# Projection phase: layer-norm statistics for chunks 8 to 24 moved from VectorE to ScalarE and GpSimd, with the chunk schedule retimed

A Trainium2 kernel in raw Bass for eight cores, reviewed for correctness before it was run.

## The reference

~~~python
import numpy as np
import jax
import jax.numpy as jnp
def _softmax(x, axis=-1):
    return jax.nn.softmax(x, axis=axis)
def _gelu(x):
    return jax.nn.gelu(x, approximate=True)
def _silu(x):
    return jax.nn.silu(x)
def _sigmoid(x):
    return jax.nn.sigmoid(x)
def _layernorm(x, axis=-1, eps=1e-5):
    m = jnp.mean(x, axis=axis, keepdims=True)
    v = jnp.var(x, axis=axis, keepdims=True)
    return (x - m) / jnp.sqrt(v + eps)
def _scatter_add(tgt, idx, src, axis=0):
    return tgt.at[idx].add(src)
def _segment_sum(src, seg, n):
    return jax.ops.segment_sum(src, seg, n)
kernel_name = 'mk_recurrent_d1_jaxref_1024_c9a68d'
def setup_inputs(seed: int = 0):
    np.random.seed(seed)
    _w = jnp.asarray
    def _L0_attn_setup():
        import jax, jax.numpy as jnp
        import numpy as np
        B, L, E, H, G, W, D = (2, 4096, 1024, 16, 2, 256, 64)
        def _rope(q, k, sin, cos):
            qe, qo = (q[..., ::2], q[..., 1::2])
            ke, ko = (k[..., ::2], k[..., 1::2])
            q_rot = jnp.concatenate([qe * cos - qo * sin, qe * sin + qo * cos], axis=-1)
            k_rot = jnp.concatenate([ke * cos - ko * sin, ke * sin + ko * cos], axis=-1)
            return (q_rot, k_rot)
        key = jax.random.key(seed)
        ks = jax.random.split(key, 8)
        kv_dim = E // (H // G)
        s = 0.02
        return {'x': jax.random.normal(ks[0], (B, L, E), jnp.float32), 'Wq1': jax.random.normal(ks[1], (E, E), jnp.float32) * s, 'Wq2': jax.random.normal(ks[2], (E, E), jnp.float32) * s, 'Wk1': jax.random.normal(ks[3], (E, kv_dim), jnp.float32) * s, 'Wk2': jax.random.normal(ks[4], (E, kv_dim), jnp.float32) * s, 'Wv': jax.random.normal(ks[5], (E, kv_dim), jnp.float32) * s, 'Wout': jax.random.normal(ks[6], (E, E), jnp.float32) * s, 'bout': jnp.zeros((E,), jnp.float32), 'lq1': jnp.full((D,), 0.1, jnp.float32), 'lk1': jnp.full((D,), 0.1, jnp.float32), 'lq2': jnp.full((D,), -0.1, jnp.float32), 'lk2': jnp.full((D,), -0.1, jnp.float32)}
    _L0_attn_in = _L0_attn_setup()
    def _L0_ffn_setup():
        import jax, jax.numpy as jnp
        import numpy as np
        DIM = 1024
        HIDDEN = 3072
        SCALE = 1.0 / 127.0
        def _dequant(w_int, dtype):
            return w_int.astype(dtype) * jnp.asarray(SCALE, dtype)
        key = jax.random.key(seed)
        k_x, k_g, k_u, k_d = jax.random.split(key, 4)
        x = jax.random.normal(k_x, (4, 2048, DIM), dtype=jnp.float32)
        w_gate = jax.random.randint(k_g, (HIDDEN, DIM), -127, 128, dtype=jnp.int32)
        w_up = jax.random.randint(k_u, (HIDDEN, DIM), -127, 128, dtype=jnp.int32)
        w_down = jax.random.randint(k_d, (DIM, HIDDEN), -127, 128, dtype=jnp.int32)
        return {'x': x, 'w_gate': w_gate, 'w_up': w_up, 'w_down': w_down}
    _L0_ffn_in = _L0_ffn_setup()
    _d = {
        "L0_attn_x": _L0_attn_in["x"],
        "L0_attn_Wq1": _L0_attn_in["Wq1"],
        "L0_attn_Wq2": _L0_attn_in["Wq2"],
        "L0_attn_Wk1": _L0_attn_in["Wk1"],
        "L0_attn_Wk2": _L0_attn_in["Wk2"],
        "L0_attn_Wv": _L0_attn_in["Wv"],
        "L0_attn_Wout": _L0_attn_in["Wout"],
        "L0_attn_bout": _L0_attn_in["bout"],
        "L0_attn_lq1": _L0_attn_in["lq1"],
        "L0_attn_lk1": _L0_attn_in["lk1"],
        "L0_attn_lq2": _L0_attn_in["lq2"],
        "L0_attn_lk2": _L0_attn_in["lk2"],
        "L0_ffn_w_gate": _L0_ffn_in["w_gate"],
        "L0_ffn_w_up": _L0_ffn_in["w_up"],
        "L0_ffn_w_down": _L0_ffn_in["w_down"],
    }
    _x0 = _d["L0_attn_x"]
    _d["L0_attn_x"] = jax.random.normal(jax.random.fold_in(jax.random.key(seed), 1), (2, 16384, 1024), dtype=_x0.dtype)
    del _x0
    return _d
def reference(L0_attn_x, L0_attn_Wq1, L0_attn_Wq2, L0_attn_Wk1, L0_attn_Wk2, L0_attn_Wv, L0_attn_Wout, L0_attn_bout, L0_attn_lq1, L0_attn_lk1, L0_attn_lq2, L0_attn_lk2, L0_ffn_w_gate, L0_ffn_w_up, L0_ffn_w_down):
    def _L0_attn_ref(x, Wq1, Wq2, Wk1, Wk2, Wv, Wout, bout, lq1, lk1, lq2, lk2):
        import jax, jax.numpy as jnp
        import numpy as np
        B, L, E, H, G, W, D = (2, 4096, 1024, 16, 2, 256, 64)
        def _rope(q, k, sin, cos):
            qe, qo = (q[..., ::2], q[..., 1::2])
            ke, ko = (k[..., ::2], k[..., 1::2])
            q_rot = jnp.concatenate([qe * cos - qo * sin, qe * sin + qo * cos], axis=-1)
            k_rot = jnp.concatenate([ke * cos - ko * sin, ke * sin + ko * cos], axis=-1)
            return (q_rot, k_rot)
        Bx, Lx, _ = x.shape
        lambda_init = 0.8
        q1 = (x @ Wq1).reshape(Bx, Lx, H, D).transpose(0, 2, 1, 3)
        q2 = (x @ Wq2).reshape(Bx, Lx, H, D).transpose(0, 2, 1, 3)
        k1 = (x @ Wk1).reshape(Bx, Lx, G, D).transpose(0, 2, 1, 3)
        k2 = (x @ Wk2).reshape(Bx, Lx, G, D).transpose(0, 2, 1, 3)
        v = (x @ Wv).reshape(Bx, Lx, G, D).transpose(0, 2, 1, 3)
        pos = jnp.arange(Lx, dtype=jnp.float32)[:, None]
        div = jnp.exp(jnp.arange(0, D, 2, dtype=jnp.float32) * (-np.log(10000.0) / D))
        sin = jnp.sin(pos * div)[None, None]
        cos = jnp.cos(pos * div)[None, None]
        q1, k1 = _rope(q1, k1, sin, cos)
        q2, k2 = _rope(q2, k2, sin, cos)
        lam = jnp.clip(jnp.exp(lq1 @ lk1) - jnp.exp(lq2 @ lk2) + lambda_init, 0.1, 0.9)
        gidx = jnp.arange(H) % G
        k1h, k2h, vh = (k1[:, gidx], k2[:, gidx], v[:, gidx])
        nw = (Lx - W) // (W // 2) + 1
        idx = jnp.arange(nw)[:, None] * (W // 2) + jnp.arange(W)[None, :]
        def win(t):
            return t[:, :, idx, :]
        scale = 1.0 / np.sqrt(D)
        def attn(qw, kw, vw):
            sc = jnp.einsum('bhnqd,bhnkd->bhnqk', qw, kw) * scale
            p = jax.nn.softmax(sc, axis=-1)
            return jnp.einsum('bhnqk,bhnkd->bhnqd', p, vw)
        a1 = attn(win(q1), win(k1h), win(vh))
        a2 = attn(win(q2), win(k2h), win(vh))
        a = a1 - lam * a2
        a = a.reshape(Bx, H, nw * W, D).transpose(0, 2, 1, 3).reshape(Bx, nw * W, E)
        a = a[:, :Lx]
        return a @ Wout + bout
    def _L0_ffn_ref(x, w_gate, w_up, w_down):
        import jax, jax.numpy as jnp
        import numpy as np
        DIM = 1024
        HIDDEN = 3072
        SCALE = 1.0 / 127.0
        def _dequant(w_int, dtype):
            return w_int.astype(dtype) * jnp.asarray(SCALE, dtype)
        wg = _dequant(w_gate, x.dtype)
        wu = _dequant(w_up, x.dtype)
        wd = _dequant(w_down, x.dtype)
        gate = jnp.einsum('bsd,hd->bsh', x, wg)
        up = jnp.einsum('bsd,hd->bsh', x, wu)
        h = jax.nn.silu(gate) * up
        return jnp.einsum('bsh,dh->bsd', h, wd)
    x = L0_attn_x
    xn = _layernorm(x, axis=-1)
    s = _L0_attn_ref(xn, L0_attn_Wq1, L0_attn_Wq2, L0_attn_Wk1, L0_attn_Wk2, L0_attn_Wv, L0_attn_Wout, L0_attn_bout, L0_attn_lq1, L0_attn_lk1, L0_attn_lq2, L0_attn_lk2)
    g = _silu(_L0_ffn_ref(xn, L0_ffn_w_gate, L0_ffn_w_up, L0_ffn_w_down))
    x = x + s * g
    return x
~~~

## The kernel before

This version passed the check below.

Parts that the change does not touch are left out, as marked.

~~~python
import numpy as np
from contextlib import ExitStack
import concourse.bass as bass
import concourse.mybir as mybir
from concourse.bass_utils import run_bass_kernel_spmd
F32 = mybir.dt.float32
BF16 = mybir.dt.bfloat16
I32 = mybir.dt.int32
AF = mybir.ActivationFunctionType
ALU = mybir.AluOpType
AX = mybir.AxisListType
B, L, E, H, G, W, D = 2, 16384, 1024, 16, 2, 256, 64
HID = 3072
NCORE = 8
QPC = 4096
NW = 16
AW = 2176
ACH = AW // 128
HT = 512
NH = QPC // HT
NGRP = NH // 2
EPS = 1e-5
INV127 = 1.0 / 127.0
C_GATE = 0.5 * INV127
C_DOWN = 0.25 * INV127 ** 3
TB = [(0, 512), (512, 512), (1024, 512), (1536, 512), (2048, 128)]
NTB = len(TB)
NCK = ACH + 8
NPS = 8
PAIRS = [(0, p) for p in range(5)] + [(1, p) for p in range(5)]
PAIRS += [(tb, p) for p in range(5, 9) for tb in (0, 1)]
PAIRS += [(tb, p) for tb in (2, 4, 3) for p in range(9)]
NPP = len(PAIRS)
assert NPP % 2 == 1
IDX = {pair: pp for pp, pair in enumerate(PAIRS)}
ORDER = [*range(12), 16, 17, 18, 19, 12, 13, 14, 15, 20, 21, 22, 23, 24]
SLOT = dict(zip(range(4, NCK), [1, 3, 4, 4, 8, 9, 10, 11, 13, 14, 15, 16, 19, 21, 23, 25, 26, 36, 38, 40, 42]))
NEED = [max(ORDER.index(c) for c in range(t0 // 128, (t0 + tn) // 128)) + 1 for t0, tn in TB]
WQ_AT = {1: 3, 4: 4, 6: 5, 8: 6, 10: 7}
VALUES_AT = {16: 0, 18: 1, 26: 2, 35: 4, 44: 3}
VALUE_ORDER = list(VALUES_AT.values())
EVICT_V_AFTER = {14: 0, 15: 1, 19: 2, 20: 4}
STORE_Q_AT = {10: (0, 0), 11: (1, 0), 18: (0, 1), 19: (1, 1), 24: (2, 0), 28: (2, 1), 33: (4, 0), 37: (4, 1), 42: (3, 0)}
CAST_WD_AT = {7: 0, 12: 1, 17: 2, 22: 3, 27: 4, 31: 5, 35: 6}
NWB = 3
NWD = 3
def by_step(f, items):
    at = {}
    for i in items:
        at.setdefault(f(i), []).append(i)
    return at
XT_AT = by_step(lambda i: SLOT[i], range(4, NCK))
STATS_AT = by_step(lambda i: i - 5 if i < 8 else SLOT[i] - 4, range(5, NCK))
SHIFT_AT = by_step(lambda i: i - 4 if i < 8 else SLOT[i] - 3, range(5, NCK))
LOADX_AT = by_step(lambda i: max(SLOT[i - 4] - 1, 0), range(8, NCK))
NM = 48
ND = 16
SPG = NM + ND
NST = SPG * NGRP
NU = 256
NJ = 8 * NH
NEND = NST + 3
NA = 3
NG = 6
NX = 4
NPT = 44
UNITS = []
for _s in range(NST):
    _u = sum(map(len, UNITS))
    UNITS.append(list(range(_u, min(_u + (2 if NM <= _s < SPG else 1), NU))))
assert sum(map(len, UNITS)) == NU
STEP_OF = {u: s for s, us in enumerate(UNITS) for u in us}
def _core_tables(qq):
    inv = np.exp(np.arange(0, D, 2, dtype=np.float64) * (-np.log(10000.0) / D))
    pos = (2048 * qq + np.arange(AW, dtype=np.float64))[None, :]
    ang = np.tile(inv, 4)[:, None] * pos
    return np.cos(ang).astype(np.float32), np.sin(ang).astype(np.float32)
def is_m(s):
    return s < NST and s % SPG < NM
def m_index(s):
    return (s // SPG) * NM + s % SPG
# ... lines 82 to 89 left out
def combine_step(u):
    r = recip_step(u // 2)
    return r + 2 if u % 2 and not NM <= r + 1 <= SPG + 1 else r + 1
def value_step(qd):
    return combine_step(4 * qd + 3) + 2
RECIP_AT = by_step(recip_step, range(NU // 2))
COMBINE_AT = by_step(combine_step, range(NU))
VALUE_AT = {value_step(qd): qd for qd in range(NU // 4)}
OUT_STEP = []
for _j in range(NJ):
    OUT_STEP.append(max(d_step(_j), value_step(8 * (_j // 8) + 7) + 1, OUT_STEP[-1] + 1 if _j else 0))
OUT_AT = {s: j for j, s in enumerate(OUT_STEP)}
assert len(VALUE_AT) == NU // 4 and max(OUT_STEP) < NST
EARLY_AT = {4 + 5 * c: c for c in range(8)}
XN_AT = {NM + c: c for c in range(8)}
LATE_AT = {SPG * g + 45 + 2 * c: 8 * g + c for g in range(1, NGRP - 1) for c in range(8)}
XLOAD_AT = {**EARLY_AT, **LATE_AT}
STAT_AT = {**{s + 3: c for s, c in EARLY_AT.items()}, **{s + 1: c for s, c in LATE_AT.items()}}
NORM_AT = {**{s + 4: c for s, c in EARLY_AT.items()}, **{s + 2: c for s, c in LATE_AT.items()}}
TURN_AT = by_step(combine_step, range(NPT))
SHARED = []
for _s in range(NEND):
    SHARED += [("tr", u) for u in TURN_AT.get(_s, [])]
    SHARED += [("op", OUT_AT[_s])] if _s in OUT_AT else []
    SHARED += [("av", VALUE_AT[_s])] if _s in VALUE_AT else []
DOWN_TILE = [ct if half % 2 == 0 else 7 - ct for half in range(NH) for ct in range(8)]
LOADS = []
BUF_OF = []
# ... lines 118 to 120 left out
for _d, _ct in enumerate(DOWN_TILE):
    if _ct in _held:
        _b = _held.index(_ct)
    else:
        _b = _last.index(min(_last)) if None not in _held else _held.index(None)
        LOADS.append((_d, _b, _last[_b]))
        _held[_b] = _ct
# ... lines 128 to 130 left out
LOAD_AT = {}
for _d, _b, _free in LOADS:
    LOAD_AT.setdefault(d_step(_free) + 1 if _free >= 0 else 24 + 6 * _b, []).append((_d, _b, _free))
TURN = {use: n for n, use in enumerate(SHARED)}
Q_AT = {STEP_OF[16 * (b - 2) + 8] + 2: b for b in range(2, ACH)}
def build_nc():
    nc = bass.Bass("TRN2", target_bir_lowering=False)
    ap = lambda name, shape, dt, kind: nc.dram_tensor(name, shape, dt, kind=kind).ap()
# ... lines 139 to 157 left out
    with ExitStack() as ctx:
        sb = lambda n, s, d: ctx.enter_context(nc.sbuf_tensor(n, s, d))
        mksem = lambda n: ctx.enter_context(nc.semaphore(n))
        ident_sb = sb("ident_sb", [128, 128], BF16)
        zbias = sb("zbias", [128, 1], F32)
        epsb = sb("epsb", [128, 1], F32)
        mhalf = sb("mhalf", [128, 1], F32)
        bcol = sb("bcol", [128, 8], F32)
        lamt = sb("lamt", [128, 8], F32)
# ... lines 167 to 184 left out
        def load_q(e, b):
            for part in range(2):
                e.wait_ge(s_qs[min(b // 4, NTB - 1)][part], 16 * 2)
            for hh in range(2):
                for half in range(2):
                    r0 = hh * 64 + half * 32
                    e.dma_start(out=q_sb[b % 2][r0:r0 + 32].rearrange("p i b s t -> p i (b s t)"),
                                in_=scr_q[b, half].rearrange("(i h r) x -> h r i x", i=2, h=2)[hh]
                                ).then_inc(s_qb[b % 2], 16)
        s_lv = mksem("s_lv")
        s_lm = mksem("s_lm")
        s_lr = mksem("s_lr")
        s_lb = mksem("s_lb")
        s_le = mksem("s_le")
        s_lc = mksem("s_lc")
        s_bo = mksem("s_bo")
        s_xa = [mksem(f"s_xa{i}") for i in range(4)]
        s_tab = [mksem(f"s_tab{i}") for i in range(NTB)]
        s_wk = mksem("s_wk")
        s_wks = mksem("s_wks")
        s_wq = [mksem(f"s_wq{i}") for i in range(NPS)]
        s_wv = mksem("s_wv")
        s_ast = mksem("s_ast")
        s_amv = mksem("s_amv")
        s_ave = mksem("s_ave")
        s_ars = mksem("s_ars")
        s_abi = mksem("s_abi")
        s_axe = mksem("s_axe")
        s_axt = mksem("s_axt")
        s_axv = mksem("s_axv")
        s_pj = mksem("s_pj")
        s_r1 = mksem("s_r1")
        s_r2 = mksem("s_r2")
        s_q1 = mksem("s_q1")
        s_q2 = mksem("s_q2")
        s_pv = mksem("s_pv")
        s_vv = mksem("s_vv")
        with ExitStack() as c1:
            sb1 = lambda n, s, d: c1.enter_context(nc.sbuf_tensor(n, s, d))
            ps1 = lambda n, s, d: c1.enter_context(nc.psum_tensor(n, s, d))
            rst = [[sb1(f"rst{i}{h}", [128, 4, NPS, 128], BF16) for h in range(2)] for i in range(2)]
            rst += [rst[0], rst[1], [sb1(f"rst4{h}", [128, 1, NPS, 128], BF16) for h in range(2)]]
            kst = [sb1(f"kst{h}", [128, AW], BF16) for h in range(2)]
            ones1 = sb1("ones1", [1, 128], F32)
            wk_sb = sb1("wk_sb", [128, 8, 256], BF16)
            wv_sb = sb1("wv_sb", [128, 8, 128], BF16)
            wq_sb = sb1("wq_sb", [128, NPS, 8, 256], BF16)
            cos_sb = [sb1(f"cos_sb{i}", [128, TB[i][1]], F32) for i in range(NTB)]
            sin_sb = [sb1(f"sin_sb{i}", [128, TB[i][1]], F32) for i in range(NTB)]
            xa_f32 = [sb1(f"xa_f32_{i}", [128, E], F32) for i in range(4)]
            xa_tm = [sb1(f"xa_tm{i}", [128, E], BF16) for i in range(2)]
            xna_fm = [sb1(f"xna_fm{i}", [128, 8, 512], BF16) for i in range(3)]
            xna_fm += [xna_fm[0], sb1("xna_fm4", [128, 8, 128], BF16)]
            rt = [sb1(f"rt{i}", [128, 512], F32) for i in range(4)]
            bnb = sb1("bnb", [128, 2, 12], F32)
            mvb = sb1("mvb", [128, NCK, 2], F32)
            ve = sb1("ve", [128, NCK], F32)
            rstd = sb1("rstd", [128, NCK], F32)
            abias = sb1("abias", [128, NCK], F32)
            lv_sb = sb1("lv_sb", [1, 256], F32)
            dots = sb1("dots", [1, 130], F32)
            bo_sb = sb1("bo_sb", [128, 8], F32)
            ps_e, ps_o, ps_x = [None] * 2, [None] * 2, [None] * 2
            ps_e[1] = ps1("ps_e1", [128, 512], F32)
            ps_x[1] = ps1("ps_x1", [128, 8, 128], BF16)
            ps_e[0] = ps1("ps_e0", [128, 512], F32)
            ps_o[1] = ps1("ps_o1", [128, 512], F32)
            ps_x[0] = ps1("ps_x0", [128, 8, 128], BF16)
            ps_o[0] = ps1("ps_o0", [128, 512], F32)
            ps_v = ps1("ps_v", [128, 512], F32)
            ps_lam = ps1("ps_lam", [128, 2], F32)
            def chunk_src(i):
                c = ORDER[i]
                if c < ACH:
                    return x_attn[c * 128:(c + 1) * 128, :]
                return x_ffn[(c - ACH) * 128:(c - ACH + 1) * 128, :]
            def chunk_dst(i):
                c = ORDER[i]
                j = c % 4 if c < ACH else c - ACH
                buf = xna_fm[c // 4] if c < ACH else xn_fm
                return buf[:, :, j * 128:j * 128 + 128]
            def project_gpsimd(e):
                e.dma_start(out=ident_sb[:], in_=iden).then_inc(s_iden, 16)
                def load_wq(t):
                    e.dma_start(out=wq_sb[:, t].rearrange("p k n -> p (k n)"),
                                in_=wq_f[t * 128:(t + 1) * 128, :]).then_inc(s_wq[t], 16)
                def rsqrt(i):
                    e.wait_ge(s_amv, i + 1)
                    e.tensor_tensor(ve[:, i:i + 1], mvb[:, i, 1:2], epsb[:], ALU.add).then_inc(s_ave, 1)
                    e.wait_ge(s_ave, i + 1)
                    e.tensor_tensor(rstd[:, i:i + 1], ve[:, i:i + 1], mhalf[:],
                                    ALU.pow).then_inc(s_ars, 1)
                e.wait_ge(s_const, 1)
                rsqrt(0)
                e.dma_start(out=wk_sb[:].rearrange("p k n -> p (k n)"), in_=wk_f).then_inc(s_wk, 16)
                rsqrt(1)
                rsqrt(2)
                load_wq(0)
                rsqrt(3)
                load_wq(1)
                rsqrt(4)
                load_wq(2)
                for pp in range(NPP):
                    tb, p = PAIRS[pp]
                    t0, tn = TB[tb]
                    if pp in WQ_AT:
                        load_wq(WQ_AT[pp])
                    if pp == 5:
                        e.dma_start(out=wv_sb[:].rearrange("p k n -> p (k n)"), in_=wv_f).then_inc(s_wv, 16)
                    if pp == 9:
                        e.wait_ge(s_bo, 16)
                        e.tensor_scalar(bcol[:], bo_sb[:], C_DOWN, None, ALU.mult).then_inc(s_bc, 1)
                    if pp in CAST_WD_AT:
                        cast_wd(e, CAST_WD_AT[pp])
                    if pp in (39, 41, 43):
                        m = (pp - 39) // 2
                        e.dma_start(out=wgut[m][:].rearrange("p k n -> p (k n)"),
                                    in_=wgu_i[m * 128:(m + 1) * 128, :]).then_inc(s_cv[m], 16)
                    if p == 0:
                        d1, d2 = kst[0][:, t0:t0 + tn], kst[1][:, t0:t0 + tn]
                        cut = lambda a: a[:, 0:tn]
                    else:
                        d1 = rst[tb][0][:, 0:tn // 128, p - 1, :]
                        d2 = rst[tb][1][:, 0:tn // 128, p - 1, :]
                        cut = lambda a: a[:, 0:tn].rearrange("p (j t) -> p j t", t=128)
                        if tb in (2, 3) and p % 4 == 1:
                            e.wait_ge(s_qs[tb - 2][p // 4], 16 * 2)
                    e.wait_ge(s_r1, pp + 1)
                    e.tensor_tensor(d1, cut(rt[0]), cut(rt[1]), ALU.subtract).then_inc(s_q1, 1)
                    e.wait_ge(s_r2, pp + 1)
                    e.tensor_tensor(d2, cut(rt[2]), cut(rt[3]), ALU.add).then_inc(s_q2, 1)
                    for i in STATS_AT.get(pp, []):
                        rsqrt(i)
            def project_sync(e):
                def load_x(i):
                    if i >= 4:
                        e.wait_ge(s_axe, i - 3)
                    e.dma_start(out=xa_f32[i % 4][:], in_=chunk_src(i)).then_inc(s_xa[i % 4], 16)
                def load_tab(tb):
                    t0, tn = TB[tb]
                    e.dma_start(out=cos_sb[tb][:], in_=tcos[:, t0:t0 + tn]).then_inc(s_tab[tb], 16)
                    e.dma_start(out=sin_sb[tb][:], in_=tsin[:, t0:t0 + tn]).then_inc(s_tab[tb], 16)
                def store_q(tb, part):
                    b0, n = TB[tb][0] // 128, TB[tb][1] // 128
                    e.wait_ge(s_q1, IDX[tb, 4 * part + 4] + 1)
                    e.wait_ge(s_q2, IDX[tb, 4 * part + 4] + 1)
                    for half in range(2):
                        e.dma_start(out=scr_q[b0:b0 + n, half].rearrange("j r (a t) -> r j a t", t=128)
                                    [:, :, 4 * part:4 * part + 4],
                                    in_=rst[tb][half][:, 0:n, 4 * part:4 * part + 4, :]).then_inc(s_qs[tb][part], 16)
                def copy_k(part, t0, t1, last):
                    e.wait_ge(s_q1, last + 1)
                    e.wait_ge(s_q2, last + 1)
                    for half in range(2):
                        for i in range(4):
                            br, g = divmod(i, 2)
                            r0 = g * 64 + half * 32
                            e.dma_start(out=k_sb[br][r0:r0 + 32, t0:t1],
                                        in_=kst[half][32 * i:32 * i + 32, t0:t1]).then_inc(s_kc[part], 16)
                for i in range(4):
                    load_x(i)
# ... lines 346 to 351 left out
                for pp in range(NPP):
                    for i in LOADX_AT.get(pp, []):
                        load_x(i)
                    if pp in (9, 11, 22):
# ... lines 356 to 370 left out
            def project_tensor(e):
# ... lines 372 to 380 left out
                def pair(pp):
# ... lines 382 to 392 left out
                    for half, ps in ((0, ps_e), (1, ps_o)):
                        for k in range(8):
                            w = wk_sb[:, k, half * 128:half * 128 + 128] if p == 0 else \
                                wq_sb[:, p - 1, k, half * 128:half * 128 + 128]
                            ins = e.matmul(ps[pp % 2][:, 0:tn], w, xna_fm[tb][:, k, 0:tn],
# ... lines 398 to 400 left out
                def values(tb):
                    vi = VALUE_ORDER.index(tb)
                    if vi == 0:
                        e.wait_ge(s_wv, 16)
                    else:
                        e.wait_ge(s_vv, vi)
                    nj = TB[tb][1] // 128
# ... lines 408 to 417 left out
                for pp in range(NPP):
                    pair(pp)
                    for i in XT_AT.get(pp, []):
                        transposes(i)
                    if pp in VALUES_AT:
                        values(VALUES_AT[pp])
                    if pp == 16:
                        e.wait_ge(s_lr, 1)
                        e.matmul(ps_lam[:], ones1[:], dots[:, 128:130],
                                 start=True, stop=True).then_inc(s_lb, 1)
            def project_vector(e):
                def stats(i):
                    buf = xa_f32[i % 4]
                    e.wait_ge(s_xa[i % 4], 16 * (i // 4 + 1))
                    e.bn_stats(bnb[:, i % 2, 0:6], buf[:, 0:512])
                    e.bn_stats(bnb[:, i % 2, 6:12], buf[:, 512:1024]).then_inc(s_ast, 1)
                    e.wait_ge(s_ast, i + 1)
                    e.bn_aggr(mvb[:, i, :], bnb[:, i % 2, :]).then_inc(s_amv, 1)
                def shift(i):
                    e.wait_ge(s_ars, i + 1)
                    e.scalar_tensor_tensor(abias[:, i:i + 1], mvb[:, i, 0:1], -1.0, rstd[:, i:i + 1],
                                           ALU.mult, ALU.mult).then_inc(s_abi, 1)
                def rope(pp):
                    tb, p = PAIRS[pp]
# ... lines 442 to 448 left out
                    pe, po = ps_e[pp % 2][:, 0:tn], ps_o[pp % 2][:, 0:tn]
                    e.tensor_tensor(rt[0][:, 0:tn], pe, cs, ALU.mult)
                    e.tensor_tensor(rt[1][:, 0:tn], po, sn, ALU.mult).then_inc(s_r1, 1)
                    if pp >= 1:
                        e.wait_ge(s_q2, pp)
                    e.tensor_tensor(rt[2][:, 0:tn], pe, sn, ALU.mult)
                    e.tensor_tensor(rt[3][:, 0:tn], po, cs, ALU.mult).then_inc(s_r2, 1)
                e.memset(zbias[:], 0.0)
                e.memset(epsb[:], EPS)
                e.memset(mhalf[:], -0.5)
                e.memset(lamc[:], 1.0)
                e.memset(ones1[:], 1.0).then_inc(s_const, 1)
# ... lines 461 to 471 left out
                e.wait_ge(s_wk, 16)
                e.tensor_scalar(wk_sb[:], wk_sb[:], 0.125, None, ALU.mult).then_inc(s_wks, 1)
                evict_x(3)
                stats(4)
                shift(4)
                for pp in range(NPP):
                    rope(pp)
                    for i in SHIFT_AT.get(pp, []):
                        shift(i)
                    for i in STATS_AT.get(pp, []):
                        stats(i)
                    if pp == 7:
                        e.wait_ge(s_lv, 16)
                        e.tensor_tensor(dots[:, 0:64], lv_sb[:, 0:64], lv_sb[:, 64:128], ALU.mult)
                        e.tensor_tensor(dots[:, 64:128], lv_sb[:, 128:192], lv_sb[:, 192:256],
                                        ALU.mult).then_inc(s_lm, 1)
                        e.wait_ge(s_lm, 1)
                        e.tensor_reduce(dots[:, 128:129], dots[:, 0:64], AX.X, ALU.add)
                        e.tensor_reduce(dots[:, 129:130], dots[:, 64:128], AX.X, ALU.add).then_inc(s_lr, 1)
                    if pp == 22:
                        e.wait_ge(s_le, 1)
                        e.tensor_tensor(lamt[:, 4:5], lamt[:, 2:3], lamt[:, 3:4],
                                        ALU.subtract).then_inc(s_lc, 1)
                        e.wait_ge(s_lc, 1)
                        e.tensor_scalar(lamt[:, 5:6], lamt[:, 4:5], 0.8, None, ALU.add).then_inc(s_lc, 1)
                        e.wait_ge(s_lc, 2)
                        e.tensor_scalar(lamt[:, 6:7], lamt[:, 5:6], 0.1, 0.9,
                                        ALU.max, ALU.min).then_inc(s_lc, 1)
                        e.wait_ge(s_lc, 3)
                        for i in range(4):
                            ins = e.tensor_scalar(lamc[:, 2 * i + 1:2 * i + 2], lamt[:, 6:7], -1.0, None,
                                                  ALU.mult)
                            if i == 3:
                                ins.then_inc(s_lamc, 1)
            def project_scalar(e):
                def normalise(i):
                    e.wait_ge(s_xa[i % 4], 16 * (i // 4 + 1))
                    e.wait_ge(s_abi, i + 1)
                    if i >= 2:
                        e.wait_ge(s_axt, i - 1)
                    e.activation(xa_tm[i % 2][:], xa_f32[i % 4][:], AF.Identity,
                                 bias=abias[:, i:i + 1], scale=rstd[:, i:i + 1]).then_inc(s_axe, 1)
                def evict_x(i):
                    e.wait_ge(s_axt, i + 1)
                    e.activation(chunk_dst(i), ps_x[i % 2][:], AF.Identity,
                                 bias=zbias[:], scale=1.0).then_inc(s_axv, 1)
                def evict_v(tb):
                    b0, n = TB[tb][0] // 128, TB[tb][1] // 128
                    e.wait_ge(s_pv, VALUE_ORDER.index(tb) + 1)
                    e.activation(v_tm[:, b0:b0 + n, :].rearrange("p j d -> p (j d)"),
                                 ps_v[:, 0:n * 128], AF.Identity, bias=zbias[:], scale=1.0).then_inc(s_vv, 1)
                e.wait_ge(s_const, 1)
                for i in range(NCK + 1):
                    if i < NCK:
                        normalise(i)
                    if i - 1 >= 4 and i != 8:
                        evict_x(i - 1)
                    if i == 7:
                        evict_x(7)
                    if i - 1 in EVICT_V_AFTER:
                        evict_v(EVICT_V_AFTER[i - 1])
                    if i - 1 == 14:
                        e.wait_ge(s_lb, 1)
                        e.activation(lamt[:, 2:4], ps_lam[:], AF.Exp,
                                     bias=zbias[:], scale=1.0).then_inc(s_le, 1)
                evict_v(3)
        s_w = [mksem(f"s_w{i}") for i in range(NWB)]
        s_cs = [mksem(f"s_cs{i}") for i in range(NWB)]
        s_wd = [mksem(f"s_wd{i}") for i in range(NWD)]
        s_wo = mksem("s_wo")
        s_x = mksem("s_x")
        s_xw = [mksem(f"s_xw{i}") for i in range(NX)]
        s_out = [mksem(f"s_out{i}") for i in range(NX)]
        s_st = mksem("s_st")
        s_mv = mksem("s_mv")
        s_ve = mksem("s_ve")
        s_rd = mksem("s_rd")
        s_bi = mksem("s_bi")
        s_xe = mksem("s_xe")
        s_xs = mksem("s_xs")
        s_xv = mksem("s_xv")
        s_ga = mksem("s_ga")
        s_up = mksem("s_up")
        s_th = mksem("s_th")
        s_u = mksem("s_u")
        s_h = mksem("s_h")
        s_s = mksem("s_s")
# ... lines 559 to 573 left out
        with ExitStack() as c2:
            sb2 = lambda n, s, d: c2.enter_context(nc.sbuf_tensor(n, s, d))
            ps2 = lambda n, s, d: c2.enter_context(nc.psum_tensor(n, s, d))
# ... lines 577 to 610 left out
            def main_gpsimd(e):
# ... lines 612 to 616 left out
                def rsqrt(c):
                    e.wait_ge(s_mv, c + 1)
                    e.tensor_tensor(ve2[:], mvb2[:, 1:2], epsb[:], ALU.add).then_inc(s_ve, 1)
                    e.wait_ge(s_ve, c + 1)
                    if c >= 1:
                        e.wait_ge(s_xe, c)
                    e.tensor_tensor(rstd2[:], ve2[:], mhalf[:], ALU.pow).then_inc(s_rd, 1)
                def signs(v):
                    e.wait_ge(s_rz, v + 1)
                    if v == 0:
                        e.wait_ge(s_lamc, 1)
                    e.tensor_tensor(rl[:, v % 4, :], rz[:, v % 4, :], lamc[:], ALU.mult).then_inc(s_rl, 1)
                def scale(u):
                    e.wait_ge(s_rl, u // 2 + 1)
                    i = 4 * (u % 2)
                    p4 = p_sb[u % 4][:].rearrange("p h b k -> p (h b) k")
                    e.tensor_tensor(p4, p4, rl[:, (u // 2) % 4, i:i + 4].unsqueeze(2).to_broadcast([128, 4, 256]),
                                    ALU.mult).then_inc(s_sc, 1)
                def add_x(j):
                    e.wait_ge(s_pr, j + 1)
                    e.wait_ge(s_xw[j % NX], 16 * (j // NX + 1))
                    e.tensor_tensor(xw[j % NX][:], xw[j % NX][:], g_sb[j % NG][:], ALU.add).then_inc(s_os, 1)
                e.wait_ge(s_vv, NTB)
                for s in range(NEND):
# ... lines 641 to 647 left out
                    if s in (11, 17, 23, 29):
                        k = (s - 11) // 3
                        e.dma_start(out=wout_sb[:, k:k + 2, :],
                                    in_=wout[128 * k:128 * k + 256, :].rearrange("(k p) n -> p k n", p=128)
                                    ).then_inc(s_wo, 16)
                    for v in RECIP_AT.get(s, []):
                        signs(v)
                        scale(2 * v)
                        scale(2 * v + 1)
                    if s in STAT_AT:
                        rsqrt(STAT_AT[s])
                    if s - 1 in OUT_AT and s < NST:
                        add_x(OUT_AT[s - 1])
            def main_sync(e):
# ... lines 662 to 699 left out
                def store(j):
                    if j == NJ - 1:
                        e.wait_ge(s_ol, 1)
                    else:
                        e.wait_ge(s_os, j + 1)
                    e.dma_start(out=tile_rows(out, j), in_=xw[j % NX][:]).then_inc(s_out[j % NX], 16)
                e.wait_ge(s_vv, NTB)
                for s in range(NEND):
# ... lines 708 to 711 left out
                    if s == 14:
                        for i in range(2):
                            e.wait_ge(s_qs[3][i], 16 * 2)
                        for j in range(NX):
                            load_xw(j)
                    for u in COMBINE_AT.get(s - 1, []):
                        if u >= NPT:
                            transpose_d(u)
                    for dd, b, free in LOAD_AT.get(s, []):
                        load_down(dd, b, free)
                    if s in Q_AT:
# ... lines 723 to 747 left out
            def main_tensor(e):
                def scores(u):
# ... lines 750 to 752 left out
                    if u == 0:
                        e.wait_ge(s_r2, NPP - 1)
                        e.wait_ge(s_axv, NCK)
                    if u == 1:
                        e.wait_ge(s_r2, NPP)
# ... lines 758 to 772 left out
                def bank_free(use):
# ... lines 774 to 779 left out
                    elif r % 2 == 0:
                        e.wait_ge(s_u, m_step(grp * NM + r // 2) + 1)
                    else:
                        e.wait_ge(s_h, grp * NM + r // 2 + 1)
                def gate(i):
# ... lines 785 to 843 left out
                def values(qd):
# ... lines 845 to 847 left out
                    if 4 * qd < NPT:
                        e.wait_ge(s_te, 4 * qd + 4)
                    else:
                        for c in range(4):
                            e.wait_ge(s_dt[c], 16 * (qd + 1 - NPT // 4))
# ... lines 853 to 871 left out
                for s in range(NST):
# ... lines 873 to 875 left out
                    if is_m(s):
                        gate(m_index(s))
                    else:
                        down(d_index(s), 0)
                    if len(us) == 2:
                        scores(us[1])
                    if is_m(s):
                        up(m_index(s))
                    else:
                        down(d_index(s), 1)
                    for u in TURN_AT.get(s, []):
                        transpose_u(u)
                    if s in OUT_AT:
# ... lines 889 to 891 left out
            def main_vector(e):
# ... lines 893 to 902 left out
                def combine(u):
# ... lines 904 to 908 left out
                    e.tensor_tensor(d_sb[u % 4][:], p_sb[u % 4][:, :, 0, :], p_sb[u % 4][:, :, 1, :],
                                    ALU.add).then_inc(s_A, 1)
                def gate_out(j):
                    e.wait_ge(s_ow, j + 1)
# ... lines 913 to 916 left out
                    e.scalar_tensor_tensor(g, ps_m[TURN["op", j] % 2][:], bcol[:, DOWN_TILE[j]:DOWN_TILE[j] + 1], g,
                                           ALU.add, ALU.mult).then_inc(s_pr, 1)
                def add_last(j):
                    e.wait_ge(s_pr, j + 1)
                    e.wait_ge(s_xw[j % NX], 16 * (j // NX + 1))
                    e.tensor_tensor(xw[j % NX][:], xw[j % NX][:], g_sb[j % NG][:], ALU.add).then_inc(s_ol, 1)
                def gate_in(s):
                    e.wait_ge(s_th, s + 1)
                    if is_m(s):
# ... lines 926 to 928 left out
                        e.scalar_tensor_tensor(u_sb[i % 2][:], tnh[s % 2][:], 1.0, ps_f[gate_use(i) % 3][:],
                                               ALU.add, ALU.mult).then_inc(s_u, 1)
                    else:
                        dd = d_index(s)
                        if dd >= NG:
                            e.wait_ge(s_os, dd - NG + 1)
                        e.scalar_tensor_tensor(g_sb[dd % NG][:], tnh[s % 2][:], 1.0,
                                               ps_f[down_use(dd) % 3][:], ALU.add, ALU.mult).then_inc(s_u, 1)
                def hidden(i):
                    e.wait_ge(s_up, i + 1)
                    e.wait_ge(s_u, m_step(i) + 1)
                    e.tensor_tensor(half_of(h_sb[:, i % NM // 2, :], i % 2), ps_f[(gate_use(i) + 1) % 3][:],
                                    u_sb[i % 2][:], ALU.mult).then_inc(s_h, 1)
                e.wait_ge(s_q2, NPP)
                e.wait_ge(s_vv, NTB)
                for s in range(NEND):
                    us = UNITS[s] if s < NST else []
                    if len(us) == 2:
                        for u in COMBINE_AT.get(s, []):
                            combine(u)
                    if us:
# ... lines 950 to 954 left out
                    if s in NORM_AT:
                        c = NORM_AT[s]
                        e.wait_ge(s_rd, c + 1)
                        e.scalar_tensor_tensor(abias2[:], mvb2[:, 0:1], -1.0, rstd2[:],
                                               ALU.mult, ALU.mult).then_inc(s_bi, 1)
                    if s - 1 in LATE_AT:
                        e.wait_ge(s_x, 16 * (LATE_AT[s - 1] + 1))
                        e.bn_stats(bnb2[:, 0:6], xc[:, 0:512])
                        e.bn_stats(bnb2[:, 6:12], xc[:, 512:1024]).then_inc(s_st, 1)
                    for v in RECIP_AT.get(s, []):
                        recips(v)
                    if len(us) == 2:
                        maxima(us[1])
                    else:
                        for u in COMBINE_AT.get(s, []):
                            combine(u)
                    if s - 2 in EARLY_AT:
# ... lines 972 to 982 left out
            def main_scalar(e):
                def exps(u, h):
# ... lines 985 to 987 left out
                    for p in range(2):
                        i = 2 * h + p
                        zi = 4 * (u % 2) + i
                        ins = e.activation(p_sb[u % 4][:, h, p, :], ps_s[(2 * u + h) % 3][:, p, :], AF.Exp,
                                           bias=negm[:, u % 4, i:i + 1], scale=1.0,
                                           accum_out=zs[:, (u // 2) % 4, zi:zi + 1])
                        if p == 1:
                            ins.then_inc(s_p, 1)
                def evict_a(qd):
# ... lines 997 to 1001 left out
                    e.activation(a_sb[hh % NA][:, 4 * ch:4 * ch + 4, tt * 128:(tt + 1) * 128],
                                 ps_m[TURN["av", qd] % 2][:].rearrange("p (c t) -> p c t", t=128),
                                 AF.Identity, bias=zbias[:], scale=C_DOWN).then_inc(s_ae, 1)
                def evict_t(u):
                    qd, c = divmod(u, 4)
# ... lines 1007 to 1009 left out
                    e.activation(dT_sb[qd % 2][:, c].rearrange("p b t -> p (b t)"),
                                 ps_m[TURN["tr", u] % 2][:].bitcast(BF16)[:, 0:512], AF.Identity,
                                 bias=zbias[:], scale=1.0).then_inc(s_te, 1)
                def normalise(c):
                    e.wait_ge(s_bi, c + 1)
                    if 1 <= c <= 8:
                        e.wait_ge(s_xs, 16 * c)
                    elif c > 8:
                        e.wait_ge(s_xv, 16 * c)
                    e.activation(xn_tm[:], xc[:], AF.Identity,
                                 bias=abias2[:], scale=rstd2[:]).then_inc(s_xe, 1)
                def tanh(s):
                    e.wait_ge(s_ga, s + 1)
                    if s >= 2:
                        e.wait_ge(s_u, s - 1)
                    use = gate_use(m_index(s)) if is_m(s) else down_use(d_index(s))
                    e.activation(tnh[s % 2][:], ps_f[use % 3][:], AF.Tanh, bias=zbias[:],
                                 scale=C_GATE if is_m(s) else C_DOWN).then_inc(s_th, 1)
                e.wait_ge(s_q2, NPP)
                for s in range(NST):
# ... lines 1030 to 1040 left out
                    if us:
                        exps(us[-1], 1)
                    for u in TURN_AT.get(s, []):
                        evict_t(u)
            with nc.Block("all") as blk:
# ... lines 1046 to 1066 left out
_BUILD_CACHE = {}
# ... lines 1068 to 1073 left out
def make_in_maps(x, wq1, wq2, wk1, wk2, wv_, wout_, bout_, lvec, wg, wu, wd):
    iden = np.eye(128, dtype=np.float32)
    tiles = lambda w: w.reshape(24, 128, 8, 128).transpose(0, 3, 2, 1).reshape(24 * 128, 1024)
    wgu = np.ascontiguousarray(np.concatenate([tiles(wg), tiles(wu)], axis=1))
    wdt = np.ascontiguousarray(wd.T.reshape(24, 128, 8, 128).transpose(2, 1, 0, 3).reshape(8 * 128, HID))
# ... lines 1079 to 1120 left out
~~~

## The change

The change takes load off VectorE in the projection phase. From chunk 8 on, ScalarE measures each chunk with two accumulating activations: one gives minus the mean, the other gives the summed squared deviation. GpSimd turns these into `rstd` and `abias`, so `normalise` no longer waits for `bn_stats`, `bn_aggr` and `shift`. The transposes, value projection and PSUM evictions are moved to later steps to fit the new pace.

~~~diff
--- before.py
+++ after.py
@@ -33,14 +33,14 @@
 NPP = len(PAIRS)
 assert NPP % 2 == 1
 IDX = {pair: pp for pp, pair in enumerate(PAIRS)}
 ORDER = [*range(12), 16, 17, 18, 19, 12, 13, 14, 15, 20, 21, 22, 23, 24]
-SLOT = dict(zip(range(4, NCK), [1, 3, 4, 4, 8, 9, 10, 11, 13, 14, 15, 16, 19, 21, 23, 25, 26, 36, 38, 40, 42]))
+SLOT = dict(zip(range(4, NCK), [1, 3, 4, 4, 8, 10, 12, 14, 15, 16, 18, 19, 20, 22, 23, 25, 26, 36, 38, 40, 42]))
 NEED = [max(ORDER.index(c) for c in range(t0 // 128, (t0 + tn) // 128)) + 1 for t0, tn in TB]
 WQ_AT = {1: 3, 4: 4, 6: 5, 8: 6, 10: 7}
-VALUES_AT = {16: 0, 18: 1, 26: 2, 35: 4, 44: 3}
+VALUES_AT = {16: 0, 20: 1, 26: 2, 35: 4, 44: 3}
 VALUE_ORDER = list(VALUES_AT.values())
-EVICT_V_AFTER = {14: 0, 15: 1, 19: 2, 20: 4}
+EVICT_V_AFTER = {14: 0, 16: 1, 19: 2, 20: 4}
 STORE_Q_AT = {10: (0, 0), 11: (1, 0), 18: (0, 1), 19: (1, 1), 24: (2, 0), 28: (2, 1), 33: (4, 0), 37: (4, 1), 42: (3, 0)}
 CAST_WD_AT = {7: 0, 12: 1, 17: 2, 22: 3, 27: 4, 31: 5, 35: 6}
 NWB = 3
 NWD = 3
@@ -49,10 +49,11 @@
     for i in items:
         at.setdefault(f(i), []).append(i)
     return at
 XT_AT = by_step(lambda i: SLOT[i], range(4, NCK))
-STATS_AT = by_step(lambda i: i - 5 if i < 8 else SLOT[i] - 4, range(5, NCK))
-SHIFT_AT = by_step(lambda i: i - 4 if i < 8 else SLOT[i] - 3, range(5, NCK))
+STATS_AT = by_step(lambda i: i - 5, range(5, 8))
+SHIFT_AT = by_step(lambda i: i - 4, range(5, 8))
+SCALE_AT = by_step(lambda i: SLOT[i - 3] + 1, range(8, NCK))
 LOADX_AT = by_step(lambda i: max(SLOT[i - 4] - 1, 0), range(8, NCK))
 NM = 48
 ND = 16
 SPG = NM + ND
@@ -208,8 +209,11 @@
         s_amv = mksem("s_amv")
         s_ave = mksem("s_ave")
         s_ars = mksem("s_ars")
         s_abi = mksem("s_abi")
+        s_am = mksem("s_am")
+        s_aq = mksem("s_aq")
+        s_ab2 = mksem("s_ab2")
         s_axe = mksem("s_axe")
         s_axt = mksem("s_axt")
         s_axv = mksem("s_axv")
         s_pj = mksem("s_pj")
@@ -240,8 +244,11 @@
             mvb = sb1("mvb", [128, NCK, 2], F32)
             ve = sb1("ve", [128, NCK], F32)
             rstd = sb1("rstd", [128, NCK], F32)
             abias = sb1("abias", [128, NCK], F32)
+            amean = sb1("amean", [128, NCK], F32)
+            asq = sb1("asq", [128, NCK], F32)
+            junk = sb1("junk", [128, E], BF16)
             lv_sb = sb1("lv_sb", [1, 256], F32)
             dots = sb1("dots", [1, 130], F32)
             bo_sb = sb1("bo_sb", [128, 8], F32)
             ps_e, ps_o, ps_x = [None] * 2, [None] * 2, [None] * 2
@@ -273,8 +280,16 @@
                     e.tensor_tensor(ve[:, i:i + 1], mvb[:, i, 1:2], epsb[:], ALU.add).then_inc(s_ave, 1)
                     e.wait_ge(s_ave, i + 1)
                     e.tensor_tensor(rstd[:, i:i + 1], ve[:, i:i + 1], mhalf[:],
                                     ALU.pow).then_inc(s_ars, 1)
+                def scale_shift(i):
+                    e.wait_ge(s_aq, i - 7)
+                    e.tensor_scalar(ve[:, i:i + 1], asq[:, i:i + 1], 1.0 / E, EPS, ALU.mult, ALU.add).then_inc(s_ave, 1)
+                    e.wait_ge(s_ave, i + 1)
+                    e.tensor_tensor(rstd[:, i:i + 1], ve[:, i:i + 1], mhalf[:], ALU.pow).then_inc(s_ars, 1)
+                    e.wait_ge(s_ars, i + 1)
+                    e.tensor_tensor(abias[:, i:i + 1], amean[:, i:i + 1], rstd[:, i:i + 1],
+                                    ALU.mult).then_inc(s_ab2, 1)
                 e.wait_ge(s_const, 1)
                 rsqrt(0)
                 e.dma_start(out=wk_sb[:].rearrange("p k n -> p (k n)"), in_=wk_f).then_inc(s_wk, 16)
                 rsqrt(1)
@@ -314,8 +329,10 @@
                     e.wait_ge(s_r2, pp + 1)
                     e.tensor_tensor(d2, cut(rt[2]), cut(rt[3]), ALU.add).then_inc(s_q2, 1)
                     for i in STATS_AT.get(pp, []):
                         rsqrt(i)
+                    for i in SCALE_AT.get(pp, []):
+                        scale_shift(i)
             def project_sync(e):
                 def load_x(i):
                     if i >= 4:
                         e.wait_ge(s_axe, i - 3)
@@ -505,9 +522,12 @@
                                 ins.then_inc(s_lamc, 1)
             def project_scalar(e):
                 def normalise(i):
                     e.wait_ge(s_xa[i % 4], 16 * (i // 4 + 1))
-                    e.wait_ge(s_abi, i + 1)
+                    if i < 8:
+                        e.wait_ge(s_abi, i + 1)
+                    else:
+                        e.wait_ge(s_ab2, i - 7)
                     if i >= 2:
                         e.wait_ge(s_axt, i - 1)
                     e.activation(xa_tm[i % 2][:], xa_f32[i % 4][:], AF.Identity,
                                  bias=abias[:, i:i + 1], scale=rstd[:, i:i + 1]).then_inc(s_axe, 1)
@@ -519,16 +539,25 @@
                     b0, n = TB[tb][0] // 128, TB[tb][1] // 128
                     e.wait_ge(s_pv, VALUE_ORDER.index(tb) + 1)
                     e.activation(v_tm[:, b0:b0 + n, :].rearrange("p j d -> p (j d)"),
                                  ps_v[:, 0:n * 128], AF.Identity, bias=zbias[:], scale=1.0).then_inc(s_vv, 1)
+                def measure(i):
+                    e.wait_ge(s_xa[i % 4], 16 * (i // 4 + 1))
+                    e.activation(junk[:], xa_f32[i % 4][:], AF.Identity, bias=zbias[:], scale=-1.0 / E,
+                                 accum_out=amean[:, i:i + 1]).then_inc(s_am, 1)
+                    e.wait_ge(s_am, i - 7)
+                    e.activation(junk[:], xa_f32[i % 4][:], AF.Square, bias=amean[:, i:i + 1], scale=1.0,
+                                 accum_out=asq[:, i:i + 1]).then_inc(s_aq, 1)
                 e.wait_ge(s_const, 1)
                 for i in range(NCK + 1):
                     if i < NCK:
                         normalise(i)
                     if i - 1 >= 4 and i != 8:
                         evict_x(i - 1)
                     if i == 7:
                         evict_x(7)
+                    if 8 <= i + 2 < NCK:
+                        measure(i + 2)
                     if i - 1 in EVICT_V_AFTER:
                         evict_v(EVICT_V_AFTER[i - 1])
                     if i - 1 == 14:
                         e.wait_ge(s_lb, 1)
~~~

## The check

The check is the build for the chip, then a run in the instruction-level simulator with its race detector on. The run must end, and the outputs must be finite and agree with the reference within bounds. The ways it can end:

A. it passes
B. a data race: two accesses to the same memory (SBUF, PSUM or DRAM) that nothing orders, a PSUM bank conflict among them
C. a semaphore race: a wait that different increments can meet, or an increment or clear that is not ordered with a wait and can change what the wait sees
D. deadlock or hang: instructions wait on each other for ever, whether the build finds the cycle, the simulator stops, or the run times out
E. NaN or inf turns up in an output or on the way
F. wrong values: finite, but they differ from the reference by more than the check allows
G. a read of memory that was never written or still holds another tile's data, or an access out of bounds
H. the build refuses the kernel: no space, an operand or instruction that the hardware rules do not allow, or a check of the builder such as low-precision accumulation
I. the chip stops the program with an error

## The review, before the run

**Arithmetic.** The first activation sums `-x/E`, so `amean` is minus the mean. `Square` with `bias=amean` sums `(x-mean)^2`. `asq/E + EPS` to the power -0.5 is `rstd`, and `amean*rstd` is the shift. This matches the population variance that `bn_aggr` gave. The accumulators are fp32; only the discarded stream is bf16. Safe.

**Counts.** `measure` runs for 8..24 in iterations 6..22. It gives 17 increments each on `s_am` and `s_aq`, and `scale_shift` gives 17 on `s_ab2`. The waits use `i - 7`, which is 1 to 17. `s_ave` and `s_ars` go on from 8, with waits `i + 1`. VectorE keeps `stats` and `shift` for 0..7, so `s_abi` ends at 8, and only `i < 8` waits on it. Each semaphore has one producer engine.

**Cross-engine data.**
- `asq` and `amean` are read after `s_aq`; `amean` was written earlier on the same engine.
- `rstd` is read by ScalarE after `s_ab2`, and the `abias` op itself waited on `s_ars`.
- The bias read of `amean` in `Square` is guarded by `e.wait_ge(s_am, i - 7)`.
- `xa_f32[i % 4]` is reloaded only after `s_axe >= i - 3`. `measure` precedes `normalise` of the same chunk on ScalarE, so that wait covers it.

**Deadlock.** `SCALE_AT` puts chunks 8..24 at pairs 4, 5, 5, 9, 11, 13, 15, 16, 17, 19, 20, 21, 23, 24, 26, 27, 37.
- At pair 4, GpSimd waits for `measure(8)`, which needs transposes(5) at pair 3.
- At pair 21 it waits for `measure(19)`, which follows `evict_x(16)` at pair 20 and precedes `evict_v(1)`.
- At pair 37 it waits for `measure(24)`, behind `evict_v(4)` (pair 35) and transposes(21) (pair 36).

TensorE can reach each of these from rope work already finished. The matching loads sit at SyncE steps `SLOT[i-4]-1`, behind normalises already issued. No cycle found.

**Reuse of `xna_fm[0]` and `ps_v`.** Chunk 12 (i=16) is transposed after pair 20, behind the tile-0 pairs and `values(0)` at 16. `VALUE_ORDER` is still 0, 1, 2, 4, 3, and the evictions follow it.

**Space.** The additions are about 2.3 KB per partition. Adding up the visible tensors and the likely outer ones gives near 212.7 KB against about 212,800 bytes. It seems to fit, with little room.

**Least trusted place: `junk`.** Every `measure` writes the one buffer `junk[:]` twice. Within one call, the `s_am` wait orders the two writes. Between most calls, nothing does. Take iterations 7 and 8:
- Iteration 7 ends with `measure(9)`, whose `Square` writes `junk` and increments `s_aq` to 2.
- Iteration 8 runs `normalise(8)`, skips the evict because of `i != 8`, then `measure(10)` writes `junk` again.
- The waits in between are `s_xa`, `s_ab2 >= 1` (which covers `measure(8)` only), `s_axt >= 7`, and the load of chunk 10, gated by `s_axe >= 7`. None implies `s_aq >= 2`.

Most later trips are alike. `normalise(i)` proves `measure(i)`, while the previous writer is `measure(i+1)`. `evict_x(i-1)` proves only `normalise(i-1)`, which was issued before that writer. The long way through GpSimd, VectorE and TensorE takes about five pairs, and `SLOT` mostly advances by one or two.

The order therefore rests on ScalarE program order alone. The Trainium skill (ScalarE: Activation LUTs) says back-to-back ACTIVATEs overlap by about 93 ns. The older code does not lean on program order: `bnb` rotates with `i % 2` although VectorE alone touches it. A detector that orders same-engine accesses only through semaphores reports a write-after-write. If it accepts in-order writes from one engine, the version passes. A wait `s_aq >= i - 8` at the head of `measure`, or separate scratch buffers with such a wait, would close it.

Chances: A 33%, B 48%, C 2%, D 5%, E 1%, F 3%, G 1%, H 6%, I 1%.
Forecast: B

## The result

The version failed with a data race.

~~~text
RaceCondition: Single-core race (core 0)
WRITE(junk) without proper synchronization with prior op WRITE(junk) which is Activation instruction #16, but this WRITE is only synchronized with Activation instructions through #15.
Prior Instruction I-16172 : ACT Activation out=[dt.bfloat16@junk_set:[[1024, 128], [1, 1024]], dt.float32@asq_set+9:[[25, 128], [1, 1]]] in=[dt.float32@xa_f32_1_set:[[1024, 128], [1, 1024]], dt.float32@amean_set+9:[[25, 128], [1, 1]], 1, 0] func=ActivationFunctionType.Square  update:S[s_aq]++1
Current Instruction I-16178 : ACT Activation out=[dt.bfloat16@junk_set:[[1024, 128], [1, 1024]], dt.float32@amean_set+10:[[25, 128], [1, 1]]] in=[dt.float32@xa_f32_2_set:[[1024, 128], [1, 1024]], dt.float32@zbias_set:[[1, 128], [1, 1]], -0.0009765625, 0] func=ActivationFunctionType.Identity  update:S[s_am]++1
~~~

## The repair

A later version passed the same check. Against the failing version:

~~~diff
--- before.py
+++ after.py
@@ -536,18 +536,20 @@
                     e.activation(chunk_dst(i), ps_x[i % 2][:], AF.Identity,
                                  bias=zbias[:], scale=1.0).then_inc(s_axv, 1)
                 def evict_v(tb):
                     b0, n = TB[tb][0] // 128, TB[tb][1] // 128
                     e.wait_ge(s_pv, VALUE_ORDER.index(tb) + 1)
                     e.activation(v_tm[:, b0:b0 + n, :].rearrange("p j d -> p (j d)"),
                                  ps_v[:, 0:n * 128], AF.Identity, bias=zbias[:], scale=1.0).then_inc(s_vv, 1)
                 def measure(i):
                     e.wait_ge(s_xa[i % 4], 16 * (i // 4 + 1))
+                    if i > 8:
+                        e.wait_ge(s_aq, i - 8)
                     e.activation(junk[:], xa_f32[i % 4][:], AF.Identity, bias=zbias[:], scale=-1.0 / E,
                                  accum_out=amean[:, i:i + 1]).then_inc(s_am, 1)
                     e.wait_ge(s_am, i - 7)
                     e.activation(junk[:], xa_f32[i % 4][:], AF.Square, bias=amean[:, i:i + 1], scale=1.0,
                                  accum_out=asq[:, i:i + 1]).then_inc(s_aq, 1)
                 e.wait_ge(s_const, 1)
                 for i in range(NCK + 1):
                     if i < NCK:
                         normalise(i)
~~~

## Why

**The lines.** `measure(i)` issues two ACTIVATEs on ScalarE. The first writes `junk[:]` and `amean[:, i:i + 1]`, and the second writes `junk[:]` and `asq[:, i:i + 1]`. There is one `junk` buffer for all seventeen chunks.

Inside one call, `e.wait_ge(s_am, i - 7)` orders the two writes. At the start of a call, the only wait is `e.wait_ge(s_xa[i % 4], 16 * (i // 4 + 1))`, which concerns the input load. It says nothing about the previous call's `Square`.

**Matching the message.** The prior instruction writes `asq_set+9` and reads `xa_f32_1`, so it is the `Square` of `measure(9)`. The current one writes `amean_set+10`, reads `xa_f32_2` and has scale -0.0009765625, which is -1/1024. It is the first activation of `measure(10)`.

Counting `project_scalar` from 1 gives the same numbers:
- Iterations 0 to 4 issue `normalise` only, #1 to #5.
- Iteration 5 issues `normalise(5)` and `evict_x(4)`, #6 and #7.
- Iteration 6 issues `normalise(6)`, `evict_x(5)` and `measure(8)`, #8 to #11.
- Iteration 7 issues `normalise(7)`, `evict_x(6)` and `evict_x(7)`, #12 to #14, then `measure(9)`, #15 and #16.
- Iteration 8 issues `normalise(8)`, #17, and then the first activation of `measure(10)`, #18.

**Why "through #15".** The wait `s_am >= 2` before #16 proves #15. Nothing between #16 and #18 proves more:
- `normalise(8)` waits for `s_ab2 >= 1`, which comes from `measure(8)`, #11.
- Its `s_axt >= 7` reaches back to the transposes of chunk 6.
- The load of chunk 10 is gated by `s_axe >= 7`, which is `normalise(6)`, #8.
- The guard `i != 8` skips the eviction in that iteration.

**Why not one call earlier.** `measure(9)` also writes `junk` after `measure(8)`. There `if i == 7: evict_x(7)` stands in between and waits for the transposes of chunk 7. Those need `normalise(7)`, #12, so #11 is covered. The transposes' own wait is in left-out lines, so this step is inferred from the data they read.

**The repair.** One wait is added at the head of `measure`:

`if i > 8:` / `e.wait_ge(s_aq, i - 8)`

`s_aq` reaches `i - 8` when the `Square` of `measure(i - 1)` completes. For i = 10 that is 2, which is #16. For i = 24 it is 16. Chunk 8 is the first writer and needs no wait. The wait cannot hang on its own account, because the awaited increment belongs to an earlier ScalarE instruction.

This gives the two writes a real order; it does not switch the check off. It changes no number, since `junk` is discarded. These are the only lines the repair adds, and it passed. The retimed `SLOT`, `VALUES_AT` and `EVICT_V_AFTER`, the GpSimd `scale_shift`, the counts and the memory added by the change were therefore sound as far as this check goes.

**Not settled.** One report is shown. By the same reasoning some later calls would probably be reported too, for example `measure(11)` after `measure(10)`; not run. The cost of the added wait is not shown. As to order, two buffers indexed by `i % 2` should also do without a new wait: from chunk 10 on, `normalise(i)` in the same iteration proves `measure(i)`, the previous writer of the buffer that `measure(i + 2)` takes. That is not run, and it needs another 2 KB per partition, which the little room left here does not hold.

## On a chip

Probably only the checker objects: every use of `junk` came in with the change and none of them reads it, while the sums go to separate columns of `amean` and `asq` that are guarded by `s_am` and `s_aq`. This rests on the code; no run on a chip is shown.

## The review in hindsight

The forecast was right, and it named the very pair of writes in the report: "Iteration 7 ends with `measure(9)`", then "`measure(10)` writes `junk` again". The deciding step was to list each wait between the two and ask what it proves. The sentence "`normalise(i)` proves `measure(i)`, while the previous writer is `measure(i+1)`" is the core of the fault; the evictions in between must also prove too little, as the review checked.

The open question was whether the detector accepts program order on one engine. The review took its evidence from the rotation of `bnb` by `i % 2`, where the wait on `s_ast` in the following call covers the buffer's previous use. The result confirms that reading.

Two small points remain. The review did not say why `measure(8)` to `measure(9)` is covered, although `evict_x(7)` in iteration 7 does it, so a reader cannot tell why it started one call later. It also proposed "separate scratch buffers with such a wait"; as to order, two alternating buffers look sufficient without the wait, because of the `s_ab2` wait in `normalise` (not run).

## What to carry to other kernels

When an instruction is used only for its accumulator, its unwanted main output is still a write, and the race detector tracks it. For a scratch buffer shared by successive calls, find the previous writer and name the wait or explicit drain that proves its completion, even when one engine (other than TensorE) issues both. A wait that proves an older call does not cover the newest one, so compare the indices when work is issued ahead of its use.
